# A change to a kernel

A Trainium2 kernel in Tile for eight cores. Each change is traced through the code before it is run; then its result is given, and at the end why.

## The inputs

From the reference program:

~~~python
kernel_name = 'mk_adj_ffn_d2_adj_r2_b25ad5'
~~~

The reference program's inputs, by name, type and shape, before any split over the cores:

~~~text
x: bfloat16 [4096, 128]
adj: bfloat16 [4096, 4096]
L0_gnn_spatial_x: bfloat16 [4096, 128]
L0_gnn_W_f: bfloat16 [128, 128]
L0_gnn_b_f: bfloat16 [128]
L0_gnn_W_s: bfloat16 [128, 128]
L0_gnn_b_s: bfloat16 [128]
L0_gnn_W_att: bfloat16 [256, 1]
L0_gnn_b_att: bfloat16 [1]
L0_ffn_U_i: bfloat16 [128, 128]
L0_ffn_V_i: bfloat16 [128, 128]
L0_ffn_b_i: bfloat16 [128]
L0_ffn_U_f: bfloat16 [128, 128]
L0_ffn_V_f: bfloat16 [128, 128]
L0_ffn_b_f: bfloat16 [128]
L0_ffn_U_c: bfloat16 [128, 128]
L0_ffn_V_c: bfloat16 [128, 128]
L0_ffn_b_c: bfloat16 [128]
L0_ffn_U_o: bfloat16 [128, 128]
L0_ffn_V_o: bfloat16 [128, 128]
L0_ffn_b_o: bfloat16 [128]
L1_gnn_Wqkv: bfloat16 [128, 384]
L1_gnn_bqkv: bfloat16 [384]
L1_gnn_Wout: bfloat16 [128, 128]
L1_gnn_bout: bfloat16 [128]
L1_gnn_graph_bias: bfloat16 [1, 1, 1]
L1_ffn_Wg: bfloat16 [128, 8]
L1_ffn_bg: bfloat16 [8]
L1_ffn_bias: bfloat16 [8]
L1_ffn_W1: bfloat16 [8, 128, 256]
L1_ffn_b1: bfloat16 [8, 256]
L1_ffn_W2: bfloat16 [8, 256, 128]
L1_ffn_b2: bfloat16 [8, 128]
~~~

## The kernel

This version passes the check below. Parts that the changes do not touch are left out, as marked.

~~~python
import contextlib
from concourse import mybir
import concourse.bass as bass
from concourse import masks
ALL = ("core_a", "core_b", "hbm")
F32 = mybir.dt.float32
BF16 = mybir.dt.bfloat16
AF = mybir.ActivationFunctionType
ALU = mybir.AluOpType
ET = mybir.EngineType
NCORE = 8
N = 4096
D = 128
R = N // NCORE
T = R // 128
KT = N // 128
HD = 32
NE = 8
L = 8
B = R // L
W = 24
TOL = 2.0 ** -4
MW = 520
I32 = mybir.dt.int32
BL = 32
FORCE = False
LNEXP = "natural_log_exp_and_others"
EXPTANH = "exp_and_others"
def input_shard_spec():
    return {
        "x": (ALL, None),
        "adj": (ALL, None),
        "L0_gnn_spatial_x": (ALL, None),
    }
def kernel(tc, ins, outs):
# ... lines 36 to 40 left out
    with st:
# ... lines 42 to 49 left out
        A = [[s0p.tile([128, HC0], BF16, name=f"A{t}_{j}") for j in range(2)] for t in range(T)]
        xz = [s0p.tile([128, T, D], BF16, name=f"xz{c}") for c in range(2)]
        def cload(eng, name, shape, src):
            t = const.tile(shape, BF16, name=name)
            eng.dma_start(out=t[:], in_=src)
            return t
# ... lines 56 to 59 left out
        Wfs = const.tile([128, 2, D], BF16, name="Wfs")
# ... lines 61 to 65 left out
        rows = const.tile([8, D], BF16, name="rows")
# ... lines 67 to 71 left out
        sc = const.tile([128, 2], BF16, name="sc")
        nc.sync.dma_start(out=sc[:, 0:1], in_=ins["L0_gnn_b_att"][:].unsqueeze(0).to_broadcast([128, 1]))
        nc.sync.dma_start(out=sc[:, 1:2], in_=ins["L1_gnn_graph_bias"][:].rearrange("a b c -> a (b c)").to_broadcast([128, 1]))
        Ug = const.tile([128, 3, D], BF16, name="Ug")
        Vg = const.tile([128, 3, D], BF16, name="Vg")
        brow = const.tile([1, 3, D], BF16, name="brow")
# ... lines 78 to 83 left out
        W1 = const.tile([128, NE, 256], BF16, name="W1")
        W2 = const.tile([128, NE, 2, D], BF16, name="W2")
# ... lines 86 to 88 left out
        bgr = const.tile([1, 2, NE], BF16, name="bgr")
        nc.sync.dma_start(out=bgr[:, 0, :], in_=ins["L1_ffn_bg"][:].unsqueeze(0))
        nc.sync.dma_start(out=bgr[:, 1, :], in_=ins["L1_ffn_bias"][:].unsqueeze(0))
        identf = const.tile([128, 128], F32, name="identf")
        masks.make_identity(nc, identf[:])
        ident = const.tile([128, 128], BF16, name="ident")
        onesb = const.tile([128, 128], BF16, name="onesb")
        epsd = const.tile([128, 2], F32, name="epsd")
        onesf = const.tile([128, 128], F32, name="onesf")
        avgb = const.tile([128, 128], BF16, name="avgb")
        cenf = const.tile([128, 128], F32, name="cenf")
        cenb = const.tile([128, 128], BF16, name="cenb")
        cenh = const.tile([128, 128], BF16, name="cenh")
        def init_consts():
            nc.vector.tensor_copy(ident[:], identf[:])
            nc.vector.memset(onesb[:], 1.0)
            nc.vector.memset(epsd[:, 0:1], 1e-9)
            nc.vector.memset(epsd[:, 1:2], 1e-5)
            nc.vector.memset(onesf[:], 1.0)
            nc.vector.memset(avgb[:], 1.0 / D)
            nc.vector.tensor_scalar(cenf[:], identf[:], -1.0 / D, None, op0=ALU.add)
            nc.vector.tensor_copy(cenb[:], cenf[:])
            nc.vector.tensor_scalar(cenh[:], cenf[:], 0.5, None, op0=ALU.mult)
        AT = big.tile([128, KT, R], BF16, name="AT")
        E = big.tile([128, KT, R], BF16, name="E")
        x1T = big.tile([128, R], F32, name="x1T")
        xTb = big.tile([128, R], BF16, name="xTb")
        halo_in = big.tile([128, 8, W], BF16, name="halo_in")
        xe = big.tile([128, W + R], BF16, name="xe")
        vmask = const.tile([1, 9, W], BF16, name="vmask")
        vrow = const.tile([1, W + R], BF16, name="vrow")
        halo = big.tile([128, 9, W], BF16, name="halo")
        cols = const.tile([128, 8], F32, name="cols")
        def layer_norm_steps(xc, v_ps, outs_, bias=0.0, w=R, tag="", pool=work):
            sq = pool.tile([128, w], BF16, name=f"sq{tag}")
# ... lines 124 to 127 left out
            lv = pool.tile([128, w], F32, name=f"lv{tag}")
            nc.scalar.activation(lv[:], v_ps, AF.Ln, bias=epsd[:, 1:2])
            yield
            rstd = pool.tile([128, w], F32, name=f"rstd{tag}")
            nc.scalar.activation(rstd[:], lv[:], AF.Exp, scale=-0.5)
            yield
            for o in outs_:
# ... lines 135 to 137 left out
                else:
                    nc.vector.scalar_tensor_tensor(o, xc, bias, rstd[:], op0=ALU.add, op1=ALU.mult)
                    yield
        def layer_norm_tail(*args, **kw):
            for _ in layer_norm_steps(*args, **kw):
                pass
        def run(steps, n):
            for _ in range(n):
                next(steps, None)
        def keep_warm(ps, n=1):
            for _ in range(n):
                nc.tensor.matmul(ps, Wqkv[:, 0:128], Wqkv[:, 0:ps.shape[-1]], start=True, stop=True, skip_group_check=True)
        def warmed(steps, ps, counts):
            for i, _ in enumerate(steps):
                keep_warm(ps, counts.get(i, 0))
                yield
        def interleave(first, second, lag):
            chains = [first] * lag
            alive = {id(first): first, id(second): second}
            for c in chains:
                next(c, None)
            while alive:
                for c in list(alive.values()):
                    try:
                        next(c)
                    except StopIteration:
                        del alive[id(c)]
        def small_consts(ps):
            c_ps = ps.tile([128, 8], F32, name="sm_ps")
            rowsf = const.tile([8, D], F32, name="rowsf")
# ... lines 168 to 171 left out
            b1_ps = ps.tile([128, 2, NE], F32, name="sm_ps")
# ... lines 173 to 175 left out
            nc.vector.tensor_copy(bat[:], sc[:, 0:1])
            nc.vector.tensor_scalar(bqs[:], cols[:, 2:3], HD ** -0.5, None, op0=ALU.mult)
            for c in range(2):
                nc.vector.tensor_scalar(wattb[:, c, :], onesf[:], cols[:, 6 + c:7 + c], None, op0=ALU.mult)
        b1 = const.tile([128, 2, NE], F32, name="b1")
        b1f = const.tile([NE, 256], F32, name="b1f")
        wattb = const.tile([128, 2, 128], BF16, name="wattb")
        scf = const.tile([128, 2], F32, name="scf")
        bat = const.tile([128, 1], F32, name="bat")
        bqs = const.tile([128, 1], F32, name="bqs")
        Us = const.tile([128, 3, D], BF16, name="Us")
        Vs = const.tile([128, 3, D], BF16, name="Vs")
        bs = const.tile([1, 3, D], BF16, name="bs")
        bgs = const.tile([1, NE], F32, name="bgs")
        Wgf = const.tile([128, NE], F32, name="Wgf")
        degs = work.tile([128, T], F32, name="degs")
        degp = work.tile([128, T, 2], F32, name="degp")
        for gi, su in enumerate((0.5, 1.0, 0.5)):
            nc.gpsimd.tensor_scalar(Us[:, gi, :], Ug[:, gi, :], su, None, op0=ALU.mult)
            nc.gpsimd.tensor_scalar(Vs[:, gi, :], Vg[:, gi, :], su * 0.5, None, op0=ALU.mult)
            nc.gpsimd.tensor_scalar(bs[:, gi, :], brow[:, gi, :], su, None, op0=ALU.mult)
        nc.gpsimd.tensor_tensor(bgs[:], bgr[:, 0, :], bgr[:, 1, :], op=ALU.add)
        nc.gpsimd.tensor_copy(Wgf[:], Wg[:])
        nc.gpsimd.memset(vmask[:, 0, :], 0.0)
        nc.gpsimd.memset(vmask[:, 1:, :], 1.0)
        nc.gpsimd.memset(vrow[:], 1.0)
        nc.gpsimd.memset(halo[:, 0, :], 0.0)
        psx = st.enter_context(contextlib.ExitStack())
        xcp = psx.enter_context(tc.psum_pool(name="psx", bufs=1))
        xc = xcp.tile([128, R], F32, name="xc")
        with tc.psum_pool(name="ps0t", bufs=4) as pst, tc.psum_pool(name="ps0", bufs=1) as ps:
            z = [s0p.tile([128, T, D], BF16, name=f"z{c}") for c in range(2)]
            zall0 = [s0p.tile([128, NCORE, 2, D], BF16, name=f"zall0{c}") for c in range(2)]
            zall1 = s0p.tile([128, NCORE, T, D], BF16, name="zall1")
            dinv = work.tile([128, T], F32, name="dinv")
            with tc.manual_schedule(engines={ET.PE, ET.DVE, ET.Activation}):
                nc.scalar.preload_act_table_set(LNEXP)
                init_consts()
                dump = s0p.tile([128, HC0], BF16, name="dump")
                deg_ps = ps.tile([128, T], F32, name="sm_ps")
                def rowsum(t, j):
                    nc.vector.tensor_scalar(dump[:], A[t][j][:], 1.0, None, op0=ALU.mult, op1=ALU.add, accum_out=degp[:, t, j:j + 1])
                def flip(t, j, g):
                    tp = pst.tile([128, 2 * R], BF16, name="tp")
                    for i in range(8):
                        k = g * 8 + i
                        nc.tensor.transpose(tp[:, i * 128:(i + 1) * 128], A[t][j][:, k * 128:(k + 1) * 128], ident[:])
                    dst = AT[:, j * 16 + g * 8:j * 16 + (g + 1) * 8, t * 128:(t + 1) * 128]
                    return dst, tp.rearrange("p (k q) -> p k q", k=8)
                def rowsum_pe(t):
                    for k in range(16):
                        nc.tensor.matmul(deg_ps[:, t:t + 1], AT[:, k, t * 128:(t + 1) * 128], onesb[:, 0:1],
                                         start=(k == 0), stop=(k == 15))
                def piece(t, j):
                    if j == 1:
                        rowsum(t, j)
                    for g in range(2):
                        dst, src = flip(t, j, g)
                        if g == 0 or (j == 0 and t != 1):
                            nc.scalar.copy(dst, src)
                        else:
                            nc.vector.tensor_copy(dst, src)
                    if j == 1:
                        rowsum_pe(t)
                st6 = work.tile([128, T, 6], F32, name="st6")
                mv = work.tile([128, T, 2], F32, name="mv")
# ... lines 242 to 244 left out
                lnv = work.tile([128, T], F32, name="lnv")
                nc.scalar.activation(lnv[:], mv[:, :, 1], AF.Ln, bias=epsd[:, 1:2])
                rs0 = work.tile([128, T], F32, name="rs0")
                nc.scalar.activation(rs0[:], lnv[:], AF.Exp, scale=-0.5)
                xn0 = s0p.tile([128, T, D], BF16, name="xn0")
                for t in range(T):
                    nc.vector.tensor_scalar(xn0[:, t, :], xz[0][:, t, :], mv[:, t, 0:1], rs0[:, t:t + 1],
                                            op0=ALU.subtract, op1=ALU.mult)
                piece(0, 0)
                zw_ps = []
                for c, src in enumerate((xn0, xz[1])):
                    tp = pst.tile([128, 2 * R], BF16, name="tp")
                    for t in range(T):
                        nc.tensor.transpose(tp[:, t * 128:(t + 1) * 128], src[:, t, :], ident[:])
                    srcT = s0p.tile([128, R], BF16, name=f"srcT{c}")
                    nc.scalar.copy(srcT[:], tp[:, 0:R])
                    zp = ps.tile([128, T, D], F32, name=f"zw{c}")
# ... lines 262 to 265 left out
                tp = pst.tile([128, 2 * R], BF16, name="tp")
# ... lines 267 to 281 left out
                lnd = work.tile([128, T], F32, name="lnd")
# ... lines 283 to 285 left out
                for c, tt in ((0, slice(0, 2)), (0, slice(2, 4)), (1, slice(0, 4))):
                    nc.vector.tensor_tensor(z[c][:, tt, :], zw_ps[c][:, tt, :],
                                            dinv[:, tt].unsqueeze(2).to_broadcast([128, tt.stop - tt.start, D]), op=ALU.mult)
                    if tt.start == 2:
                        nc.vector.tensor_copy(*flip(3, 1, 1))
                nc.vector.tensor_copy(scf[:], sc[:])
                def edge(g):
                    if g >= 6:
                        nc.scalar.activation(E[:, g * 4:(g + 1) * 4, :], AT[:, g * 4:(g + 1) * 4, :], AF.Exp, scale=scf[:, 1:2])
                        return
                    ex = s0p.tile([128, 4, R], BF16, name=f"ex{g % 2}")
                    nc.scalar.activation(ex[:], AT[:, g * 4:(g + 1) * 4, :], AF.Exp, scale=scf[:, 1:2])
                    nc.vector.tensor_scalar(E[:, g * 4:(g + 1) * 4, :], AT[:, g * 4:(g + 1) * 4, :], 0.0, None, op0=ALU.not_equal)
                    nc.vector.tensor_mul(E[:, g * 4:(g + 1) * 4, :], E[:, g * 4:(g + 1) * 4, :], ex[:])
                small_consts(ps)
                dg = s0p.tile([128, T, 128], F32, name="dg")
                nc.vector.tensor_tensor(dg[:], identf[:].unsqueeze(1).to_broadcast([128, T, 128]),
                                        dinv[:].unsqueeze(2).to_broadcast([128, T, 128]), op=ALU.mult)
                for g in range(2):
                    edge(g)
                nc.vector.tensor_copy(vrow[:, 0:W], vmask.rearrange("o r w -> o (r w)")[:, bass.ds(pid_v * W, W)])
            with tc.collective(replica_groups=groups, shared_outs=[zall0[0][:], zall0[1][:], zall1[:]], sems=3) as cc:
                for c, (dst, src) in enumerate(((zall0[0], z[0][:, 0:2, :]), (zall0[1], z[0][:, 2:4, :]), (zall1, z[1][:]))):
                    inc = cc.remote_dma_broadcast_einops(dst.rearrange("p r t f -> p r (t f)"), src.rearrange("p t f -> p (t f)"),
                                                         remote_sem=cc.sems[c], repeat="R p f -> S p R f")
                    cc.wait_inc(cc.sems[c], inc, acquire=[dst[:]])
            H = [work.tile([128, R], BF16, name=f"H{c}") for c in range(2)]
            halves = [slice(256, R), slice(0, 256)]
            with tc.manual_schedule(engines={ET.PE, ET.DVE, ET.Activation}):
                m0 = pst.tile([128, R], F32, name="tp")
                a_ps = [ps.tile([128, hv.stop - hv.start], F32, name=n) for n, hv in zip(("zw0", "zw1"), halves)]
                xc_ps = [xc[:, h] for h in halves]
                m1 = [pst.tile([128, hv.stop - hv.start], F32, name="tp") for hv in halves]
                for i, (tt, r) in enumerate([(tt, r) for tt in range(T) for r in range(NCORE)]):
                    nc.tensor.matmul(m0[:], zall0[tt // 2][:, r, tt % 2, :], AT[:, r * T + tt, :], start=(i == 0), stop=(i == KT - 1), skip_group_check=True)
                    if i == 15:
                        db_ps = ps.tile([128, R], F32, name="sm_ps")
                        nc.tensor.matmul(db_ps[:], onesf[:], dg.rearrange("p t q -> p (t q)"), start=True, stop=True)
                edge(2)
                edge(3)
                dbc = work.tile([128, R], F32, name="dbc")
                nc.scalar.copy(dbc[:], db_ps[:])
                edge(4)
                m = work.tile([128, R], BF16, name="msg0")
                nc.vector.tensor_mul(m[:], m0[:], dbc[:])
                nc.vector.tensor_scalar(H[0][:], m[:], cols[:, 0:1], 0.0, op0=ALU.add, op1=ALU.max)
                for g in range(5, 8):
                    edge(g)
                nc.scalar.dma_start(out=W1[:], in_=ins["L1_ffn_W1"][:].rearrange("e d h -> d e h"))
                nc.scalar.dma_start(out=W2[:], in_=ins["L1_ffn_W2"][:].rearrange("e (p c) d -> p e c d", c=2))
                def gather(i):
                    for k in range(KT):
                        nc.tensor.matmul(m1[i][:], zall1[:, k // T, k % T, :], AT[:, k, halves[i]], start=(k == 0), stop=(k == KT - 1))
                        yield
                zg = s0p.tile([128, R], F32, name="zg")
                ga = s0p.tile([128, R], BF16, name="ga")
                t2 = s0p.tile([128, R], BF16, name="t2")
                def branch1(i):
                    hv = halves[i]
                    w = hv.stop - hv.start
                    m = s0p.tile([128, w], BF16, name=f"msg1{i}")
                    nc.vector.tensor_mul(m[:], m1[i][:], dbc[:, hv])
                    yield
                    nc.vector.tensor_scalar(H[1][:, hv], m[:], cols[:, 1:2], 0.0, op0=ALU.add, op1=ALU.max)
                    yield
                    nc.tensor.matmul(a_ps[i][:], wattb[:, 1, :], H[1][:, hv], start=False, stop=True)
                    yield
                    nc.tensor.matmul(xc_ps[i], cenb[:], H[1][:, hv], start=False, stop=False, skip_group_check=True)
                    yield
                    nc.vector.tensor_scalar(zg[:, hv], a_ps[i][:], bat[:], -80.0, op0=ALU.add, op1=ALU.max)
                    yield
                    nc.scalar.activation(zg[:, hv], zg[:, hv], AF.Exp, scale=-1.0)
                    yield
                    nc.scalar.activation(zg[:, hv], zg[:, hv], AF.Ln, bias=onesf[:, 0:1])
                    yield
                    nc.scalar.activation(ga[:, hv], zg[:, hv], AF.Exp, scale=-1.0)
                    yield
                    nc.vector.tensor_sub(t2[:, hv], H[0][:, hv], H[1][:, hv])
                    yield
                    nc.vector.tensor_mul(t2[:, hv], t2[:, hv], ga[:, hv])
                    yield
                    nc.tensor.matmul(xc_ps[i], cenb[:], t2[:, hv], start=False, stop=False, skip_group_check=True)
                    yield
                    yield from layer_norm_steps(xc_ps[i], a_ps[i][:], [xe[:, W + hv.start:W + hv.stop]], w=w, tag=str(i), pool=s0p)
                run(gather(0), KT + 1)
                first, second = branch1(0), gather(1)
                run(second, 2)
                nc.tensor.matmul(xc[:], cenb[:], xTb[:], start=True, stop=False, skip_group_check=True)
                for j, hw in enumerate(halves):
                    nc.tensor.matmul(a_ps[j][:], wattb[:, 0, :], H[0][:, hw], start=True, stop=False)
                run(first, 2)
                run(second, 4)
                run(first, 8)
                run(second, 18)
                run(first, 2)
                run(second, KT)
                interleave(first, warmed(branch1(1), m0[:, 0:320], {2: 2, 3: 6, 10: 2, 12: 5}), 0)
                nc.scalar.preload_act_table_set(EXPTANH)
            nc.gpsimd.tensor_tensor(x1T[:], xTb[:], H[1][:], op=ALU.add)
            nc.gpsimd.tensor_tensor(x1T[:], x1T[:], t2[:], op=ALU.add)
        s0.__exit__(None, None, None)
        late = st.enter_context(tc.sbuf_pool(name="late", bufs=1))
        with tc.collective(replica_groups=groups, shared_outs=[halo_in[:]], sems=1) as cc:
            inc = cc.remote_dma_broadcast_einops(halo_in[:], xe[:, R:R + W], remote_sem=cc.sems[0], repeat="R p f -> S p R f")
            cc.wait_inc(cc.sems[0], inc, acquire=[halo_in[:]])
        x1a = late.tile([128, NCORE, R], F32, name="x1a")
        with tc.collective(replica_groups=groups, shared_outs=[x1a[:]], sems=1) as cc:
            inc = cc.remote_dma_broadcast_einops(x1a[:], x1T[:], remote_sem=cc.sems[0], repeat="R p f -> S p R f")
            cc.wait_inc(cc.sems[0], inc, acquire=[x1a[:]])
        Wc = const.tile([128, D], BF16, name="Wc")
        cbo = const.tile([128, 2], F32, name="cbo")
        bgb = const.tile([128, NE], F32, name="bgb")
        def out_consts(ps):
            wsum = work.tile([128, 1], F32, name="wsum")
            nc.vector.tensor_reduce(wsum[:], Wout[:], axis=mybir.AxisListType.X, op=ALU.add)
            yield
            nc.vector.tensor_scalar(wsum[:], wsum[:], 1.0 / D, None, op0=ALU.mult)
            yield
            nc.vector.tensor_scalar(Wc[:], Wout[:], wsum[:], None, op0=ALU.subtract)
            yield
            Woutf = work.tile([128, D], F32, name="Woutf")
            nc.vector.tensor_copy(Woutf[:], Wout[:])
            yield
            c_ps = ps[:, 0:2]
            nc.tensor.matmul(c_ps[:, 0:1], Woutf[:], cols[:, 4:5], start=True, stop=True)
            yield
            nc.vector.tensor_add(cbo[:, 0:1], c_ps[:, 0:1], cols[:, 5:6])
            yield
            nc.tensor.matmul(c_ps[:, 1:2], cenf[:], cbo[:, 0:1], start=True, stop=True)
            yield
            nc.vector.tensor_copy(cbo[:, 1:2], c_ps[:, 1:2])
            yield
            g_ps = ps[:, 8:8 + NE]
            nc.tensor.matmul(g_ps, onesf[0:1, :], bgs[:], start=True, stop=True)
            yield
            nc.vector.tensor_copy(bgb[:], g_ps)
            yield
        Hall = big.tile([128, B, L], BF16, name="Hall")
        Hst = big.tile([128, B], BF16, name="Hst")
        Cst = big.tile([128, 2, B], F32, name="Cst")
        okc = big.tile([128, 8], F32, name="okc")
        x2T = big.tile([128, R], F32, name="x2T")
        xn2 = big.tile([128, R], BF16, name="xn2")
        xn2a = late.tile([128, NCORE, R], BF16, name="xn2a")
        msg = big.tile([128, 8], BF16, name="msg")
        bnd = big.tile([128, NCORE, 8], BF16, name="bnd")
        with tc.psum_pool(name="ps_rec", bufs=2) as ps, tc.psum_pool(name="ps_rec1", bufs=1) as ps1, \
                tc.sbuf_pool(name="rec", bufs=3) as rec, \
                tc.manual_schedule(engines={ET.PE, ET.DVE, ET.Activation}):
            nc.vector.tensor_copy(halo[:, 1:, :], halo_in[:])
            nc.vector.tensor_copy(xe[:, 0:W], halo.rearrange("p r w -> p (r w)")[:, bass.ds(pid_v * W, W)])
            def preload(s):
                g_ig = ps.tile([128, 2, B], F32, name="g_ig")
                g_o = ps.tile([128, B], F32, name="g_o")
                sl = slice(s, s + (B - 1) * L + 1, L)
                tgt = (g_ig[:, 0, :], g_ig[:, 1, :], g_o[:])
                for gi in range(3):
                    nc.tensor.matmul(tgt[gi], Us[:, gi, :], xe[:, sl], start=(gi != 1), stop=False, skip_group_check=True)
                for gi in range(3):
                    nc.tensor.matmul(tgt[gi], bs[:, gi, :], vrow[:, sl], start=False, stop=(s == 0), skip_group_check=True)
                return g_ig, g_o, tgt
            v2 = ps1.tile([128, R], F32, name="v2")
            keep_warm(v2[:, 0:384], 6)
            nxt = preload(0)
            Hp = HC = None
            for s in range(W + L):
                g_ig, g_o, tgt = nxt
                if s > 0:
                    for gi in range(3):
                        nc.tensor.matmul(tgt[gi], Vs[:, gi, :], Hp, start=False, stop=True, skip_group_check=True)
                if s + 1 < W + L:
                    nxt = preload(s + 1)
                tg = rec.tile([128, 2, B], F32, name="tg")
                nc.scalar.activation(tg[:], g_ig[:], AF.Tanh)
                to = rec.tile([128, B], F32, name="to")
                nc.scalar.activation(to[:], g_o[:], AF.Tanh)
                C = ps1.tile([128, B], F32, name="C")
                if s > 0:
                    u = rec.tile([128, B], F32, name="u")
                    nc.vector.scalar_tensor_tensor(u[:], tg[:, 0, :], 1.0, tg[:, 1, :], op0=ALU.add, op1=ALU.mult)
                    nc.vector.tensor_add(C[:], u[:], HC[:])
                else:
                    nc.vector.scalar_tensor_tensor(C[:], tg[:, 0, :], 1.0, tg[:, 1, :], op0=ALU.add, op1=ALU.mult)
                tcn = ps1.tile([128, B], F32, name="tcn")
                nc.scalar.activation(tcn[:], C[:], AF.Tanh, scale=0.5)
                Hn = Hall[:, :, s - W] if s >= W else Hst[:] if s == W - 1 else rec.tile([128, B], BF16, name="Hn")[:]
                nc.vector.scalar_tensor_tensor(Hn, to[:], 1.0, tcn[:], op0=ALU.add, op1=ALU.mult)
                if s < W + L - 1:
                    HC = rec.tile([128, B], F32, name="HC")
                    nc.vector.scalar_tensor_tensor(HC[:], Hn, 0.5, C[:], op0=ALU.mult, op1=ALU.mult)
                Hp = Hn
                if s == W - 1 or s == W + L - 1:
                    nc.vector.tensor_copy(Cst[:, (s - W + 1) // L, :], C[:])
                keep_warm(v2[:, 128:], 3)
                keep_warm(v2[:, 416:])
                if s == 12:
                    consts = out_consts(v2)
                if s >= 12:
                    run(consts, 1)
                k = s + 20
                if 24 <= k < KT:
                    nc.vector.tensor_scalar(AT[:, k, :], AT[:, k, :], 0.0, None, op0=ALU.not_equal)
                    nc.vector.tensor_mul(E[:, k, :], E[:, k, :], AT[:, k, :])
                if s == W + L - 1:
                    nc.scalar.preload_act_table_set(LNEXP)
            Hf = Hall.rearrange("p b l -> p (b l)")
            nc.tensor.matmul(xc[:], cenh[:], Hf, start=False, stop=True, skip_group_check=True)
            warm = ps.tile([128, 2, B], F32, name="g_ig").rearrange("p g b -> p (g b)")
            for _ in range(6):
                keep_warm(warm)
            for i, _ in enumerate(layer_norm_steps(xc[:], v2[:], [xn2[:]])):
                if i == 1:
                    for _ in range(14):
                        keep_warm(warm)
        psx.close()
        def check_local():
                dd = work.tile([128, 2, B], F32, name="dd")
                nc.vector.tensor_sub(dd[:, 0, 1:], Hst[:, 1:], Hall[:, 0:B - 1, L - 1])
                yield
                nc.vector.tensor_sub(dd[:, 1, 1:], Cst[:, 0, 1:], Cst[:, 1, 0:B - 1])
                yield
                nc.vector.tensor_mul(dd[:, :, 1:], dd[:, :, 1:], dd[:, :, 1:])
                yield
                nc.vector.tensor_scalar(dd[:, :, 1:], dd[:, :, 1:], TOL * TOL, None, op0=ALU.is_le)
                yield
                nc.vector.tensor_copy(msg[:, 0:1], Hst[:, 0:1])
                yield
                nc.vector.tensor_copy(msg[:, 1:2], Hall[:, B - 1, L - 1:L])
                yield
                ce = work.tile([128, 2], F32, name="ce")
                nc.vector.tensor_copy(ce[:, 0:1], Cst[:, 0, 0:1])
                yield
                nc.vector.tensor_copy(ce[:, 1:2], Cst[:, 1, B - 1:B])
                yield
                nc.vector.tensor_copy(msg[:, 2:4], ce[:])
                yield
                nc.vector.tensor_sub(msg[:, 4:6], ce[:], msg[:, 2:4])
                yield
                cnt = work.tile([128, 1], F32, name="cnt")
                nc.vector.tensor_reduce(cnt[:], dd[:, :, 1:], axis=mybir.AxisListType.XY, op=ALU.add)
                yield
                nc.vector.tensor_copy(msg[:, 6:7], cnt[:])
                yield
                nc.vector.memset(msg[:, 7:8], 0.0)
                yield
        with tc.collective(replica_groups=groups, shared_outs=[xn2a[:]], sems=1) as cc:
            inc = cc.remote_dma_broadcast_einops(xn2a[:], xn2[:], remote_sem=cc.sems[0], repeat="R p f -> S p R f")
            cc.wait_inc(cc.sems[0], inc, acquire=[xn2a[:]])
        QT = big.tile([128, R], BF16, name="QT")
        KTt = [late.tile([128, R], BF16, name=f"KTt{r}") for r in range(NCORE)]
        Vt = [late.tile([128, T, D], BF16, name=f"Vt{r}") for r in range(NCORE)]
        attn = big.tile([128, R], BF16, name="attn")
        xn3l = big.tile([128, R], BF16, name="xn3l")
        x2h = big.tile([128, R], BF16, name="x2h")
        x2l = big.tile([128, R], BF16, name="x2l")
        x3h = big.tile([128, R], BF16, name="x3h")
        x3l = big.tile([128, R], BF16, name="x3l")
        x3T = big.tile([128, R], F32, name="x3T")
        xn3 = big.tile([128, R], BF16, name="xn3")
        xn3f = big.tile([128, R], F32, name="xn3f")
        o_all = [late.tile([128, NCORE, w], BF16, name=f"o_all{i}") for i, w in enumerate((R // 2, MW - R // 2))]
        okr = big.tile([1, 4], F32, name="okr")
        o_msg = big.tile([128, MW], BF16, name="o_msg")
        o_own = o_msg[:, 0:R].rearrange("p (t f) -> p t f", t=T)
        acc = big.tile([128, T, D], F32, name="acc")
        def exchange_bnd():
            with tc.collective(replica_groups=groups, shared_outs=[bnd[:]], sems=1) as cc:
                inc = cc.remote_dma_broadcast_einops(bnd[:], msg[:], remote_sem=cc.sems[0], repeat="R p f -> S p R f")
                cc.wait_inc(cc.sems[0], inc, acquire=[bnd[:]])
        def check_bnd():
            db = work.tile([128, 2, NCORE - 1], F32, name="db")
            db2 = work.tile([128, NCORE - 1], F32, name="db2")
            nc.vector.tensor_sub(db[:, 0, :], bnd[:, 1:, 0], bnd[:, 0:NCORE - 1, 1])
            yield
            nc.vector.tensor_sub(db[:, 1, :], bnd[:, 1:, 2], bnd[:, 0:NCORE - 1, 3])
            yield
            nc.vector.tensor_sub(db2[:], bnd[:, 1:, 4], bnd[:, 0:NCORE - 1, 5])
            yield
            nc.vector.tensor_add(db[:, 1, :], db[:, 1, :], db2[:])
            yield
            nc.vector.tensor_mul(db[:], db[:], db[:])
            yield
            nc.vector.tensor_scalar(db[:], db[:], TOL * TOL, None, op0=ALU.is_le)
            yield
            nc.vector.tensor_reduce(okc[:, 0:1], db[:], axis=mybir.AxisListType.XY, op=ALU.add)
            yield
            nc.vector.tensor_reduce(okc[:, 1:2], bnd[:, :, 6], axis=mybir.AxisListType.X, op=ALU.add)
            yield
            gd = work.tile([128, T], F32, name="gd")
            nc.vector.tensor_scalar(gd[:], degs[:], scf[:, 1:2], None, op0=ALU.mult)
            yield
            nc.vector.tensor_mul(gd[:], gd[:], gd[:])
            yield
            nc.vector.tensor_scalar(gd[:], gd[:], 900.0, None, op0=ALU.is_le)
            yield
            nc.vector.tensor_reduce(okc[:, 2:3], gd[:], axis=mybir.AxisListType.X, op=ALU.add)
            yield
        def post_attention(ps):
            fin = ps.tile([128, R], F32, name="g2_ps", bufs=1)
            xc3 = ps.tile([128, R], F32, name="y_ps")
            v3 = ps.tile([128, R], F32, name="y_ps")
            nc.tensor.matmul(xc3[:], cenb[:], x2h[:], start=True, stop=False)
            nc.tensor.matmul(xc3[:], cenb[:], x2l[:], start=False, stop=False)
            warm = ps.tile([128, R], F32, name="h_ps")
            keep_warm(warm[:, 0:384], 5)
            nc.tensor.matmul(xc3[:], Wc[:], attn[:], start=False, stop=True)
            nc.tensor.matmul(fin[:], Wout[:], attn[:], start=True, stop=True)
            keep_warm(warm[:, 0:384], 1)
            for i, _ in enumerate(layer_norm_steps(xc3[:], v3[:], [xn3[:], xn3f[:]], bias=cbo[:, 1:2])):
                if i == 1:
                    keep_warm(warm[:, 0:384], 6)
            nc.vector.tensor_sub(xn3l[:], xn3f[:], xn3[:])
            nc.vector.scalar_tensor_tensor(x3T[:], fin[:], cbo[:, 0:1], x2T[:], op0=ALU.add, op1=ALU.add)
            nc.gpsimd.tensor_copy(x3h[:], x3T[:])
            nc.gpsimd.tensor_tensor(x3l[:], x3T[:], x3h[:], op=ALU.subtract)
        def moe(ps):
            tok = [slice(t, R, T) for t in range(T)]
            bcs = [128, T, NE]
            with tc.sbuf_pool(name="moe", bufs=1) as mo:
                hs_ = {}
                def first(e):
                    for c in range(2):
                        h_ps = ps.tile([128, R], F32, name="h_ps")
                        nc.tensor.matmul(h_ps[:], W1[:, e, c::2], xn3[:], start=True, stop=True)
                        hs_[e, c] = mo.tile([128, R], BF16, name=f"hh{e}{c}"), h_ps
                def relu(e, c, dve=False):
                    hh, h_ps = hs_[e, c]
                    if dve:
                        nc.vector.tensor_scalar(hh[:], h_ps[:], b1[:, c, e:e + 1], 0.0, op0=ALU.add, op1=ALU.max)
                    else:
                        nc.scalar.activation(hh[:], h_ps[:], AF.Relu, bias=b1[:, c, e:e + 1])
                lg = work.tile(bcs, F32, name="lg")
                top = work.tile([128, T, 8], F32, name="top")
                dm = work.tile([128, T], F32, name="dm")
                ed = work.tile([128, T], F32, name="ed")
                c1 = work.tile(bcs, F32, name="c1")
                c2 = work.tile(bcs, F32, name="c2")
                w1 = work.tile([128, T], F32, name="w1")
                w2 = work.tile([128, T], F32, name="w2")
                cb = work.tile(bcs, F32, name="cb")
                combT = big.tile([NE, R], BF16, name="combT")
                ys = {}
                def second(e, hf):
                    y_ps = ps.tile([128, 2, D], F32, name="h_ps" if hf == 1 and e % 2 else "y_ps")
                    for i in range(2):
                        for c in range(2):
                            nc.tensor.matmul(y_ps[:, i, :], hs_[e, c][0][:, tok[2 * hf + i]], W2[:, e, c, :], start=(c == 0), stop=(c == 1))
                    ys[e, hf] = y_ps
                def add(e, hf):
                    for i in range(2):
                        t = 2 * hf + i
                        dst = o_own if e == NE - 1 else acc
                        y = ys[e, hf][:, i, :]
                        if e == 0 and hf == 0:
                            nc.vector.tensor_scalar(acc[:, t, :], y, cb[:, t, e:e + 1], None, op0=ALU.mult)
                        else:
                            nc.vector.scalar_tensor_tensor(dst[:, t, :], y, cb[:, t, e:e + 1], acc[:, t, :], op0=ALU.mult, op1=ALU.add)
                first(0)
                relu(0, 0)
                relu(0, 1)
                lg_ps = ps.tile(bcs, F32, name="g_ps", bufs=1)
                for t in range(T):
                    nc.tensor.matmul(lg_ps[:, t, :], xn3[:, tok[t]], Wg[:], start=True, stop=False)
                    nc.tensor.matmul(lg_ps[:, t, :], xn3l[:, tok[t]], Wg[:], start=False, stop=True)
                first(1)
                second(0, 0)
                nc.vector.tensor_tensor(lg[:], lg_ps[:], bgb[:].unsqueeze(1).to_broadcast(bcs), op=ALU.add)
                for t in range(T):
                    nc.vector.max(top[:, t, :], lg[:, t, :])
                nc.vector.tensor_sub(dm[:], top[:, :, 1], top[:, :, 0])
                relu(1, 0)
                nc.scalar.activation(ed[:], dm[:], AF.Exp)
                relu(1, 1)
                first(2)
                relu(2, 0)
                relu(2, 1)
                nc.vector.tensor_tensor(c1[:], lg[:], top[:, :, 0:1].to_broadcast(bcs), op=ALU.is_ge)
                nc.vector.tensor_tensor(c2[:], lg[:], top[:, :, 1:2].to_broadcast(bcs), op=ALU.is_ge)
                nc.vector.tensor_scalar(w1[:], ed[:], 1.0, None, op0=ALU.add)
                nc.vector.reciprocal(w1[:], w1[:])
                nc.vector.tensor_mul(w2[:], ed[:], w1[:])
                nc.vector.tensor_sub(w1[:], w1[:], w2[:])
                nc.vector.tensor_mul(c1[:], c1[:], w1[:].unsqueeze(2).to_broadcast(bcs))
                nc.vector.tensor_mul(c2[:], c2[:], w2[:].unsqueeze(2).to_broadcast(bcs))
                nc.vector.tensor_add(cb[:], c1[:], c2[:])
                ct_ps = ps.tile([NE, R], F32, name="g_ps", bufs=1)
                a_ps = ps.tile([128, T, D], F32, name="g2_ps", bufs=1)
                second(1, 0)
# ... lines 674 to 716 left out
        def kpart(j, src, ps):
            k_ps = ps.tile([128, 2, R], F32, name="s_ps")
            nc.tensor.matmul(k_ps[:, 0, :], Wqkv[:, D:2 * D], src, start=True, stop=True)
            nc.vector.tensor_scalar(KTt[j][:], k_ps[:, 0, :], cols[:, 3:4], None, op0=ALU.add)
        def vpart(j, src, ps):
            v_ps = ps.tile([128, 2, R], F32, name="s_ps")
            for t in range(T):
                nc.tensor.matmul(v_ps[:, 1, t * 128:(t + 1) * 128], src[:, t * 128:(t + 1) * 128],
                                 Wqkv[:, 2 * D:3 * D], start=True, stop=True)
            nc.vector.tensor_copy(Vt[j].rearrange("p t d -> p (t d)"), v_ps[:, 1, :])
        def fallback():
            hA = E[:, 8:16, :]
            scr = AT.rearrange("p k q -> p (k q)")
            S = scr[:, 0:2 * N].bitcast(F32)
            P = scr[:, 2 * N:3 * N]
            Ar = scr[:, 3 * N:4 * N]
            PT = [E[:, g * 4:(g + 1) * 4, :].rearrange("p a b -> p (a b)").rearrange("p (k q) -> p k q", q=128) for g in range(2)]
            with tc.psum_pool(name="fb_ps", bufs=1) as ps, tc.sbuf_pool(name="fb", bufs=1) as fb:
                Hc = fb.tile([128, 1], BF16, name="Hc")
                Cc = fb.tile([128, 1], F32, name="Cc")
                xb = fb.tile([128, BL], BF16, name="xb")
                hb = fb.tile([128, BL], BF16, name="hb")
                G = fb.tile([128, 3, BL], F32, name="G")
                tg = fb.tile([128, 3], F32, name="fb_tg")
                uu = fb.tile([128, 2], F32, name="fb_u")
                mk = fb.tile([128, R], F32, name="fb_mk")
                mx = fb.tile([128, 2], F32, name="fb_mx")
                Qr = fb.tile([128, 128], BF16, name="Qr")
                av = fb.tile([128, 128], BF16, name="av")
                xc = ps.tile([128, R], F32, name="fb_xc")
                v = ps.tile([128, R], F32, name="fb_v")
# ... lines 748 to 752 left out
                for r in range(NCORE):
                    with tc.For_i(0, R, BL) as i:
# ... lines 755 to 760 left out
                        for j in range(BL):
# ... lines 762 to 764 left out
                            nc.scalar.activation(tg[:], tg[:], AF.Tanh)
                            nc.vector.scalar_tensor_tensor(uu[:, 0:1], tg[:, 0:1], 1.0, tg[:, 1:2], op0=ALU.add, op1=ALU.mult)
                            nc.vector.scalar_tensor_tensor(uu[:, 1:2], Hc[:], 0.5, Cc[:], op0=ALU.mult, op1=ALU.mult)
                            nc.vector.tensor_add(Cc[:], uu[:, 0:1], uu[:, 1:2])
                            nc.scalar.activation(uu[:, 0:1], Cc[:], AF.Tanh, scale=0.5)
                            nc.vector.scalar_tensor_tensor(Hc[:], tg[:, 2:3], 1.0, uu[:, 0:1], op0=ALU.add, op1=ALU.mult)
                            nc.vector.tensor_copy(hb[:, j:j + 1], Hc[:])
                        nc.vector.tensor_copy(hA[:, r, :][:, bass.ds(i, BL)], hb[:])
                for r in range(NCORE):
                    nc.vector.scalar_tensor_tensor(x1a[:, r, :], hA[:, r, :], 0.5, x1a[:, r, :], op0=ALU.mult, op1=ALU.add)
                    nc.tensor.matmul(xc[:], cenf[:], x1a[:, r, :], start=True, stop=True)
                    layer_norm_tail(xc[:], v[:], [xn2a[:, r, :]])
# ... lines 777 to 780 left out
                nc.tensor.matmul(xc[:], Wqkv[:, 0:D], xn2[:], start=True, stop=True)
                nc.vector.tensor_scalar(QT[:], xc[:], cols[:, 2:3], HD ** -0.5, op0=ALU.add, op1=ALU.mult)
            with tc.psum_pool(name="fb_kv", bufs=1) as ps:
                for r in range(NCORE):
                    kpart(r, xn2a[:, r, :], ps)
                    vpart(r, xn2a[:, r, :], ps)
            with tc.psum_pool(name="fb_ps2", bufs=1) as ps, tc.sbuf_pool(name="fb2", bufs=1) as fb:
                mk = fb.tile([128, R], F32, name="fb_mk")
                mx = fb.tile([128, 2], F32, name="fb_mx")
                xc = ps.tile([128, R], F32, name="fb_xc")
                o_ps = ps.tile([128, 128], F32, name="fb_o")
                tp = ps.tile([128, 2 * R], BF16, name="fb_tp")
                for t in range(T):
                    qs = slice(t * 128, (t + 1) * 128)
                    nc.sync.dma_start(out=Ar, in_=adj_d[qs, :])
                    for h in range(4):
                        hs = slice(h * HD, (h + 1) * HD)
                        for r in range(NCORE):
                            ks = slice(r * R, (r + 1) * R)
                            nc.tensor.matmul(xc[:], QT[hs, qs], KTt[r][hs, :], start=True, stop=True)
                            nc.vector.scalar_tensor_tensor(S[:, ks], Ar[:, ks], scf[:, 1:2], xc[:], op0=ALU.mult, op1=ALU.add)
                            nc.vector.tensor_scalar(mk[:], Ar[:, ks], 0.0, None, op0=ALU.not_equal)
                            nc.vector.tensor_mul(S[:, ks], S[:, ks], mk[:])
                            nc.vector.tensor_scalar(mk[:], mk[:], 1e9, -1e9, op0=ALU.mult, op1=ALU.add)
                            nc.vector.tensor_add(S[:, ks], S[:, ks], mk[:])
                        nc.vector.tensor_reduce(mx[:, 0:1], S, axis=mybir.AxisListType.X, op=ALU.max)
# ... lines 807 to 809 left out
                        nc.vector.reciprocal(mx[:, 1:2], mx[:, 1:2])
                        nc.vector.tensor_scalar(P, S, mx[:, 1:2], None, op0=ALU.mult)
                        for g in range(KT // 8):
                            for i in range(8):
# ... lines 814 to 824 left out
        with tc.psum_pool(name="ps_s", bufs=3) as ps, tc.sbuf_pool(name="pp", bufs=4) as pp, \
                tc.manual_schedule(engines={ET.PE, ET.DVE, ET.Activation}):
            num = psa.tile([128, R], F32, name="num")
            den = psa.tile([128, R], F32, name="den")
            q_ps = ps.tile([128, 2, R], F32, name="s_ps")
            nc.tensor.matmul(q_ps[:, 0, :], Wqkv[:, 0:D], xn2[:], start=True, stop=True)
            nc.scalar.activation(QT[:], q_ps[:, 0, :], AF.Identity, bias=bqs[:], scale=HD ** -0.5)
            def scores(k):
                res = []
                for hp in range(2):
                    s_ps = ps.tile([128, 2, R], F32, name="s_ps")
                    for i in range(2):
                        h = hp * 2 + i
                        nc.tensor.matmul(s_ps[:, i, :], KTt[k // T][h * HD:(h + 1) * HD, (k % T) * 128:(k % T + 1) * 128],
                                         QT[h * HD:(h + 1) * HD, :], start=True, stop=True)
                    res.append(s_ps)
                return res
            Ej = E.rearrange("p (r t) q -> p r t q", t=T)
            def fetch(j):
                xs = pp.tile([128, R], BF16, name="xs", bufs=2)
                nc.vector.tensor_copy(xs[:], xn2a[:, bass.ds(slot1[j], 1), :].rearrange("p o f -> p (o f)"))
                return xs
            zerosb = pp.tile([128, 128], BF16, name="zerosb", bufs=1)
            nc.vector.memset(zerosb[:], 0.0)
            def weigh(k, pms):
                if k > 0 and k < KT - 1 and (k < 2 * T or k % T >= 2 or k >= KT - T):
                    w = 384 if k < 2 * T else 256
                    nc.tensor.matmul(den[:, 0:w], zerosb[:], pms[0][:, 0, 0:w], start=False, stop=False, skip_group_check=True)
                for h in range(4):
                    hs = slice(h * HD, (h + 1) * HD)
                    nc.tensor.matmul(num[hs, :], Vt[k // T][:, k % T, hs], pms[h // 2][:, h % 2, :], start=(k == 0), stop=(k == KT - 1), skip_group_check=True)
                for h in range(4):
                    hs = slice(h * HD, (h + 1) * HD)
                    nc.tensor.matmul(den[hs, :], onesb[:, 0:HD], pms[h // 2][:, h % 2, :], start=(k == 0), stop=(k == KT - 1), skip_group_check=True)
            xs1 = []
            def first_slot(k):
                if k == 1:
                    xs1.append(fetch(1))
                if k == 2:
                    kpart(1, xs1[0], ps)
                if k == 3:
                    vpart(1, xs1[0], ps)
            kpart(0, xn2[:], ps)
            warm = ps.tile([128, 2, R], F32, name="s_ps")
# ... lines 869 to 871 left out
            for k in range(KT):
                pms = []
                for hp in range(2):
                    p = pp.tile([128, 2, R], BF16, name="p")
                    nc.scalar.activation(p[:], cur[hp][:], AF.Exp)
                    pm = pp.tile([128, 2, R], BF16, name="pm", bufs=6)
                    nc.vector.tensor_tensor(pm[:], p[:], Ej[:, bass.ds(slot1[k // T], 1), k % T, :].to_broadcast([128, 2, R]), op=ALU.mult)
                    pms.append(pm)
                if k == 5:
# ... lines 881 to 885 left out
                if k == 16:
                    nc.vector.scalar_tensor_tensor(x2T[:], Hf, 0.5, x1T[:], op0=ALU.mult, op1=ALU.add)
                    nc.gpsimd.tensor_copy(x2h[:], x2T[:])
                    nc.gpsimd.tensor_tensor(x2l[:], x2T[:], x2h[:], op=ALU.subtract)
                if k == 18:
                    exchange_bnd()
# ... lines 892 to 910 left out
        with tc.psum_pool(name="ps_t", bufs=2) as ps, tc.manual_schedule(engines={ET.PE, ET.DVE, ET.Activation}):
            lden = big.tile([128, R], F32, name="lden")
            nc.scalar.activation(lden[:], den[:], AF.Ln)
            rden = work.tile([128, R], F32, name="rstd")
            nc.scalar.activation(rden[:], lden[:], AF.Exp, scale=-1.0)
            nc.vector.tensor_mul(attn[:], num[:], rden[:])
            okd = work.tile([128, R], F32, name="okd")
            nc.vector.tensor_scalar(okd[:], lden[:], -34.5, None, op0=ALU.is_ge, op1=ALU.add, accum_out=okc[:, 3:4])
            nc.vector.tensor_scalar(okd[:], lden[:], 69.0, None, op0=ALU.is_le, op1=ALU.add, accum_out=okc[:, 4:5])
            okt = work.tile([128, 1], F32, name="okt")
            nc.vector.tensor_reduce(okt[:], okc[:, 0:5], axis=mybir.AxisListType.X, op=ALU.add)
            want = 2 * R + 2 * (NCORE - 1) + NCORE * 2 * (B - 1) + T
            nc.vector.memset(o_msg[:, R:MW], 0.0)
            nc.vector.tensor_scalar(o_msg[:, R:R + 1], okt[:], -1.0, float(want), op0=ALU.mult, op1=ALU.add)
            post_attention(ps)
            moe(ps)
        psa_stack.close()
        def exchange_out():
            rows_out = out.rearrange("(r p h t) f -> h p r (t f)", r=NCORE, p=128, h=2)
            with tc.collective(replica_groups=groups, shared_outs=[o[:] for o in o_all], sems=2) as cc:
                for i in range(2):
                    src = o_msg[:, 0:R // 2] if i == 0 else o_msg[:, R // 2:MW]
                    inc = cc.remote_dma_broadcast_einops(o_all[i][:], src, remote_sem=cc.sems[i], repeat="R p f -> S p R f")
                    cc.wait_inc(cc.sems[i], inc, acquire=[o_all[i][:]])
            for i in range(2):
                nc.sync.dma_start(out=rows_out[i], in_=o_all[i][:, :, 0:R // 2])
        exchange_out()
        with tc.psum_pool(name="ps_f", bufs=1) as ps:
            fails = work.tile([128, 1], F32, name="fails")
            nc.vector.tensor_reduce(fails[:], o_all[1][:, :, R // 2], axis=mybir.AxisListType.X, op=ALU.add)
            f_ps = ps.tile([1, 1], F32, name="f_ps")
            nc.tensor.matmul(f_ps[:], onesf[:, 0:1], fails[:], start=True, stop=True)
            badi = work.tile([1, 1], I32, name="badi")
            nc.vector.tensor_scalar(badi[:], f_ps[:], 0.0, None, op0=ALU.is_equal if FORCE else ALU.not_equal)
        bad = nc.values_load(badi[:], min_val=0, max_val=1)
        with tc.If(bad > 0):
# ... lines 947 to 949 left out
~~~

## The check

Each version is built for the chip and then run in the instruction-level simulator with its race detector on. The run must end, and the outputs must be finite and agree with the reference within bounds. A version can fail by a data race, a semaphore race, a deadlock, NaN or inf, wrong values, a read of memory that it has not written, or a refusal by the build. The simulator fills memory that was never written with NaN and refuses most reads of bytes that still belong to an earlier tile. Tile gives a tile its slot at its first write; tiles of one tag take their slots in the order in which the code first writes them, while other ready work may be reordered; a deadlock over slots is found when the kernel is built.

## Change 1, to the kernel above

~~~diff
--- before.py
+++ after.py
@@ -484,8 +484,8 @@
                     run(consts, 1)
                 k = s + 20
                 if 24 <= k < KT:
-                    nc.vector.tensor_scalar(AT[:, k, :], AT[:, k, :], 0.0, None, op0=ALU.not_equal)
-                    nc.vector.tensor_mul(E[:, k, :], E[:, k, :], AT[:, k, :])
+                    nc.gpsimd.tensor_scalar(AT[:, k, :], AT[:, k, :], 0.0, None, op0=ALU.not_equal)
+                    nc.gpsimd.tensor_tensor(E[:, k, :], E[:, k, :], AT[:, k, :], op=ALU.mult)
                 if s == W + L - 1:
                     nc.scalar.preload_act_table_set(LNEXP)
             Hf = Hall.rearrange("p b l -> p (b l)")
~~~

### Trace

1. The diff has one hunk, in the recurrence loop over `s`. The `tensor_scalar(... not_equal)` on `AT[:, k, :]` and the product into `E[:, k, :]` move from `nc.vector` to `nc.gpsimd`; `tensor_mul` becomes `tensor_tensor(..., op=ALU.mult)`. Buffers touched: `AT` and `E`, both SBUF BF16 [128, 32, 512]. No tag, slot, PSUM tile or explicit semaphore changes.

2. Loop trips. `k = s + 20` under `24 <= k < KT` with KT = 32 gives s = 4 (k = 24), s = 8 (k = 28) and s = 11 (k = 31). At s = 3 k is 23 and at s = 12 k is 32, so both skip. Eight pairs are issued, each on [128, 512]. The set is exactly the groups of `edge(g)` with `g >= 6`, namely k = 24..27 and 28..31, which take `AF.Exp` straight into `E` with no mask. Each chunk is still masked once.

3. Is the operand legal on GpSimd? The Trainium skill's PSUM page bars that engine from PSUM. `AT` and `E` come from `big`, in SBUF (`nc.scalar.copy(dst, src)` writes `AT` from PSUM). `E` is written from `AT` and `ex`. No PSUM operand appears. Dtypes are bf16 in and out on both, shapes equal at [128, 512], partitions 0 to 127. The kernel already runs `nc.gpsimd.tensor_scalar(Us[:, gi, :], Ug[:, gi, :], su, None, op0=ALU.mult)` on bf16 and `nc.gpsimd.tensor_tensor` on tiles. The new element is the op `not_equal`, an elementwise compare with an immediate; the Trainium skill states no list of ALU ops that engine refuses. A residual doubt remains there.

4. Values. `not_equal` against 0.0 gives 1.0 or 0.0, both exact in bf16. The product of `E` with that mask is `E` or 0, exact in any fp32 path. The ops are in place with the same pattern for input and output, so each element is read before its own position is written. The result equals the vector version's.

5. Can the second GpSimd op read stale bytes of the first? The Trainium skill's GPSIMD page warns that consecutive Pool instructions are no barrier between its cores, for reads of partitions that a different core wrote. Here core c writes partitions 16c to 16c+15 of `AT[:, k, :]` and reads the same partitions back. The access is also a tracked tile dependency, for which Tile emits the needed wait. That closes the pair.

6. Earlier accessors of those bytes. `E[:, 24:32, :]` is written by ScalarE in `edge(6)` and `edge(7)`, which also read `AT`. TensorE reads `AT` in the `m0` loop and in `gather(i)`, up to the last trip of `interleave`. DVE and ScalarE wrote `AT` in `piece`. Does GpSimd overwrite `AT` before a matmul has read it? All these are ordinary tile accesses traced earlier in the code, so the write-after-read edges cross from PE and ACT to GpSimd and get semaphores. Leaving the engine outside `manual_schedule(engines={ET.PE, ET.DVE, ET.Activation})` alters who orders its queue, not whether dependencies are tracked.

7. Later accessors. The score loop reads `Ej[:, bass.ds(slot1[k // T], 1), k % T, :]` on DVE, a view of `E` with a runtime index. Formerly a DVE-to-DVE order, it now needs a Pool-to-DVE edge. The view is derived from `E.rearrange`, and the write precedes it in the trace, so the wait is generated against any slot it may hit. `fallback` reuses `AT` as `scr` and `E` as `hA`, in the late `tc.If`; that is ordered by the same tracking.

8. Queue cycle? GpSimd work near it is `x1T` adds before and `x2h`/`x2l` at k == 16 after. The halo and `x1a` collectives come earlier in code, and `xn2a` later. The masks need only values complete before the recurrence. If the masks sit behind a collective's wait on that queue, every core still sends, because `x1T` and `xe` depend on nothing in the masks. No recurrence step waits for a mask: neither `Hn` nor `C` reads `AT` or `E`. The DVE-reading score loop comes later, and `xn2` does not depend on `E`. No cycle forms.

9. DVE loses two ops in each of eight trips; no recurrence step inside the loop read their results. The shared port pair only makes one engine block, per the SBUF page, which costs time.

10. Forecast: no fault was found. The riskiest new access is the DVE read of `Ej` after a GpSimd write of `E`, closed by the tracked `E[:, k, :]` write; the remaining doubt is a build refusal of `not_equal` on that engine. A pass is expected.

Verdict before the run: it passes the check (chance of passing: 83 in 100).

### Result

The version was refused by the build.

~~~text
AssertionError: tensor_scalar on nc.gpsimd: op0=not_equal and op1=bypass must each be one of bypass, add, subtract, mult, max, min, is_equal, is_gt, is_ge, is_le, is_lt, the Pool engine's TENSOR_SCALAR op set (neuron-cc: NCC_IXCG966 "Instruction engine check failed (Pool)"; a bit-vector op pair is a Vector-engine-only form there, NCC_IBIR766). not_equal and the bit-vector ops run on nc.vector.tensor_scalar; divide, pow, mod and abs_max on neither engine's tensor_scalar
~~~

## Trying a fix

The build refuses `nc.gpsimd.tensor_scalar(AT[:, k, :], AT[:, k, :], 0.0, None, op0=ALU.not_equal)`, the first line that the change moved. The message names op0=not_equal and op1=bypass; bypass is in the Pool set and `not_equal` is not. Step 3 of the trace only left this open as a doubt. The build asserts at s = 4, the first trip with k = 24. The other printed `not_equal` lines run on `nc.vector`, and `mult` in the moved product is a different instruction. A repair has to supply the same 0/1 mask from allowed ops. Moving the line back to `nc.vector` would build but undo half the change. Two `is_equal` against 0.0 keep it on GpSimd: the first gives 1 for a zero, the second inverts that.

~~~diff
--- before.py
+++ after.py
@@ -485,5 +485,5 @@
                 k = s + 20
                 if 24 <= k < KT:
-                    nc.gpsimd.tensor_scalar(AT[:, k, :], AT[:, k, :], 0.0, None, op0=ALU.not_equal)
+                    nc.gpsimd.tensor_scalar(AT[:, k, :], AT[:, k, :], 0.0, 0.0, op0=ALU.is_equal, op1=ALU.is_equal)
                     nc.gpsimd.tensor_tensor(E[:, k, :], E[:, k, :], AT[:, k, :], op=ALU.mult)
                 if s == W + L - 1:
~~~

Both ops are now in the set that the message lists, and the mask is exact: zero gives 1 then 0, any other value gives 0 then 1. No tile, slot or semaphore is added, and the in-place access is unchanged. The remaining risk is a fault behind the refusal, in the product on GpSimd or the ordering of `E` towards the score loop. Tracked accesses should cover the latter, so a pass is likely. Chance of passing: 90 in 100.

The patched version passed the check.

The run confirms that the set accepts `is_equal` as both ops and that the two-stage mask gives values within the bounds; it was not run on a chip. The patch cures the fault for the check and keeps both moved instructions on `nc.gpsimd`, so no part of the change is given up and no order is added. No other printed `nc.gpsimd` line uses `not_equal`, so none needs mending.

## Why change 1 failed

The rule that decides the case is printed in the message: each ALU op of a `tensor_scalar` on `nc.gpsimd` must belong to the Pool engine's own set, which is narrower than what `nc.vector` takes. A missing second op counts as bypass and is allowed, so `op0` alone was at fault. Before the change, the mask line stood on `nc.vector`, where the message says `not_equal` runs.

On a chip. The build refuses this version, so no program exists and nothing reaches a chip.

The trace in hindsight. Step 3 went wrong. It reached the right place, calling `not_equal` "an elementwise compare with an immediate" and recording "A residual doubt remains there", but then let having found no list of refused ops stand as grounds for a pass. It took the existing `nc.gpsimd.tensor_scalar` lines as precedent although it saw that the op was new: those on `Us`, `Vs` and `bs` use only `ALU.mult`. Every printed `not_equal` before the change was on `nc.vector`, so the edit introduced a pairing of op and engine with no example in the printed kernel. That was visible before the run, though the exact set is printed only in the message. Step 10 again named this very refusal and still ranked a pass above it.

Step 6 also errs, without bearing on the result: `run(second, KT)` exhausts `gather(1)` before `interleave`, which runs only the two `branch1` chains and warming matmuls, none of whose printed lines reads `AT`. The reads of `AT` in `gather` therefore do not last to the last trip of `interleave`.

The patched version keeps both the GpSimd pair of step 5 and the edge on `E` from GpSimd to DVE of step 7, and its pass bears both steps out in the simulator.

To carry over. When a `tensor_scalar` is moved to `nc.gpsimd` or written there, check each ALU op against the Pool set in the message; existing `ALU.mult` calls there do not license `not_equal`.
